# A change to a kernel

A Trainium2 kernel in raw Bass. Each change is traced through the code before it is run; then its result is given, and at the end why.

## The inputs

From the reference program:

~~~python
kernel_name = 'mk_gnn_preln_d1_gnn_r64_9ec9bb'
~~~

The reference program's inputs, by name, type and shape:

~~~text
x: float32 [10000, 512]
src: int32 [5000]
dst: int32 [5000]
L0_gnn_Wp0: float32 [512, 512]
L0_gnn_bp0: float32 [512]
L0_gnn_Wl0: float32 [512, 512]
L0_gnn_bl0: float32 [512]
L0_gnn_Wr0: float32 [512, 512]
L0_gnn_g0: float32 [512]
L0_gnn_be0: float32 [512]
L0_gnn_Wp1: float32 [512, 512]
L0_gnn_bp1: float32 [512]
L0_gnn_Wl1: float32 [512, 512]
L0_gnn_bl1: float32 [512]
L0_gnn_Wr1: float32 [512, 512]
L0_gnn_g1: float32 [512]
L0_gnn_be1: float32 [512]
L0_gnn_Wp2: float32 [512, 512]
L0_gnn_bp2: float32 [512]
L0_gnn_Wl2: float32 [512, 512]
L0_gnn_bl2: float32 [512]
L0_gnn_Wr2: float32 [512, 512]
~~~

## The kernel

This version passes the check below. Parts that the changes do not touch are left out, as marked.

~~~python
from contextlib import ExitStack
import concourse.bass as bass
from concourse import mybir
P = 128
ALU = mybir.AluOpType
ACT = mybir.ActivationFunctionType
F32 = mybir.dt.float32
F32R = mybir.dt.float32r
BF16 = mybir.dt.bfloat16
# ... lines 10 to 19 stand in the diff
def sweep(eng, count, ring, low, high, body):
    first, end = 1 - low // ring, (count - high) // ring
    def written_out(i):
        body(i // ring, i % ring, lambda d: 0 <= i + d < count)
    for i in range(-high, first * ring):
        written_out(i)
    with eng.Fori(first, end) as j:
        for s in range(ring):
            body(j, s, lambda d: True)
    for i in range(end * ring, count - low):
        written_out(i)
def sage_kernel(nc, x_in, src_in, dst_in, weights, out):
    N, D = x_in.shape
    E = src_in.shape[0]
    K = D // P
    NODE_TILES = -(-N // P)
    LAST_ROWS = N - (NODE_TILES - 1) * P
    EDGE_TILES = -(-E // P)
    EDGES = EDGE_TILES * P
    EDGE_ROWS = E // EDGE_TILES
# ... lines 40 to 45 stand in the diff
            return ctx.enter_context(nc.sbuf_tensor(name, shape, dt))
        def sem(name):
            return ctx.enter_context(nc.semaphore(name))
        def sems(name, n):
            return [sem(f"{name}{i}") for i in range(n)]
        node_x = nc.dram_tensor("node_x", [NODE_TILES * P, D], F32).ap()
        edge_table = nc.dram_tensor("edge_table", [EDGES + 1, D], F32).ap()
        bank = [ctx.enter_context(nc.psum_tensor(f"bank{i}", [P, 512], F32)) for i in range(8)]
        stage = {m: sb(f"stage_{m}", [P, K, D], F32) for m in "plr"}
        w_high = {m: sb(f"w_high_{m}", [P, K, D], F32R) for m in "plr"}
        w_low = {m: sb(f"w_low_{m}", [P, K, D], F32R) for m in "plr"}
        bias_stage = {m: sb(f"bias_stage_{m}", [P, D], F32) for m in "pl"}
        bias = {m: sb(f"bias_{m}", [P, D], F32) for m in "pl"}
# ... lines 59 to 63 left out
        below = sb("below", [P, P], F32)
# ... lines 65 to 71 stand in the diff
        digit_b = sb("digit_b", [P, P], BF16)
        ident_b = sb("ident_b", [P, P], BF16)
        dst_i = sb("dst_i", [P, EDGE_TILES], I32)
        src_i = sb("src_i", [P, EDGE_TILES], I32)
        hi_i = sb("hi_i", [P, EDGE_TILES], I32)
        lo_i = sb("lo_i", [P, EDGE_TILES], I32)
# ... lines 78 to 84 stand in the diff
        start = sb("start", [P, P], F32)
# ... lines 86 to 89 left out
        rank_in_tile = sb("rank_in_tile", [P, EDGE_TILES], F32)
        rank_i = sb("rank_i", [P, EDGE_TILES], I32)
        rank_hi = sb("rank_hi", [P, EDGE_TILES], F32)
        rank_lo = sb("rank_lo", [P, EDGE_TILES], F32)
        edge_count = sb("edge_count", [P, EDGE_TILES], F32)
        sorted_dst_i = sb("sorted_dst_i", [P, EDGE_TILES], I32)
        sorted_dst = sb("sorted_dst", [P, EDGE_TILES], F32)
        sorted_hi = sb("sorted_hi", [P, EDGE_TILES], F32)
        sorted_lo = sb("sorted_lo", [P, EDGE_TILES], F32)
        sorted_src = sb("sorted_src", [P, EDGE_TILES], I32)
        sorted_share = sb("sorted_share", [P, EDGE_TILES], F32)
        dst_row = sb("dst_row", [P, 1 + EDGES], F32)
        hot = dst_row[:, 1:1 + EDGES].bitcast(BF16).rearrange("p (a t c) -> p a t c", a=2, c=P)
# ... lines 103 to 108 left out
        same = sb("same", [P, EDGE_RING, P], F32R)
        carries = sb("carries", [P, EDGE_RING, P], F32)
        h_pre = sb("h_pre", [P, D], F32)
        h_high = sb("h_high", [P, D], F32R)
        h_low = sb("h_low", [P, D], F32R)
        agg = sb("agg", [P, EDGE_RING, K, P], F32)
        agg_high = sb("agg_high", [P, K, P], F32R)
        agg_low = sb("agg_low", [P, K, P], F32R)
# ... lines 117 to 122 stand in the diff
                words = ring * width // (2 if dt == BF16 else 1)
                view = flat[:, at:at + words].bitcast(dt)
                views.append(view.rearrange("p (s c) -> p s c", s=ring))
                at += words
# ... lines 127 to 148 stand in the diff
        in_rstd = sb("in_rstd", [P, NODE_RING], F32)
# ... lines 150 to 155 left out
        w_loaded = {m: sem(f"w_loaded_{m}") for m in "plr"}
        bias_loaded = {m: sem(f"bias_loaded_{m}") for m in "pl"}
        affine_loaded = sem("affine_loaded")
        w_high_done = {m: sem(f"w_high_done_{m}") for m in "plr"}
        w_low_done = {m: sem(f"w_low_done_{m}") for m in "plr"}
        shift_done = sem("shift_done")
        bias_product = {m: sem(f"bias_product_{m}") for m in "pl"}
        bias_done = {m: sem(f"bias_done_{m}") for m in "pl"}
# ... lines 164 to 169 stand in the diff
        hot_done = sem("hot_done")
        counted = sem("counted")
        prep = sem("prep")
        prep_pe = sem("prep_pe")
        lookup_counts = sem("lookup_counts")
        diag_done = sem("diag_done")
        row_done = sem("row_done")
        hot_t_done = sem("hot_t_done")
        in_tile_done = sem("in_tile_done")
        table_copied = sem("table_copied")
        table_added = sem("table_added")
# ... lines 181 to 189 stand in the diff
        srow_done = sem("srow_done")
        srow_copied = sem("srow_copied")
        owner_ready = sem("owner_ready")
        e_idx = sem("e_idx")
        e_gathered = sems("e_gathered", EDGE_RING)
# ... lines 195 to 203 left out
        e_agg = sem("e_agg")
# ... lines 205 to 233 left out
        def reach(eng, s, value):
            if not isinstance(value, int) or value > 0:
                eng.wait_ge(s, value)
        class Phase:
            def __init__(self, l, count, ring):
                self.l, self.count, self.ring = l, count, ring
            def at(self, j, s, d):
                return j * self.ring + (s + d), (s + d) % self.ring, j + (s + d) // self.ring
            def tiles(self, t):
                return t + (self.l * self.count + 1)
# ... lines 244 to 249 stand in the diff
            return Phase(l, NODE_TILES, NODE_RING)
        def all_edge_rows_stored(eng, l):
            for s in range(EDGE_RING):
                eng.wait_ge(e_stored[s], DMA * (l + 1) * (-(-(EDGE_TILES - s) // EDGE_RING)))
# ... lines 254 to 258 left out
        def _(sp):
# ... lines 260 to 291 left out
            for l in range(LAYERS):
# ... lines 293 to 311 left out
                def move_nodes(j, s, alive):
# ... lines 313 to 318 left out
                    if alive(-2):
                        t, slot, turn = ph.at(j, s, -2)
                        last = isinstance(t, int) and t == NODE_TILES - 1 and l == LAYERS - 1
# ... lines 322 to 325 left out
                    if l == LAYERS - 1 and alive(3):
                        t, slot, turn = ph.at(j, s, 3)
                        rows = P if not isinstance(t, int) or t < NODE_TILES - 1 else LAST_ROWS
                        if not isinstance(t, int) or t >= NODE_RING:
                            sp.wait_ge(n_out, ph.tiles(t - NODE_RING))
                        sp.dma_start(residual[0:rows, slot, :], x_in[bass.ds(t * P, rows), :]
# ... lines 332 to 337 stand in the diff
        def _(pool):
            def triangle(buf, compare, sign=1):
                nc.gpsimd.affine_select(out=buf[:], in_=ones[:], compare_op=compare, fill=0.0, base=0,
                                        pattern=[[sign, P]], channel_multiplier=-sign).then_inc(consts, 1)
            nc.gpsimd.memset(dst_i[:], PAD_NODE).then_inc(pads_done, 1)
            nc.gpsimd.memset(src_i[:], 0).then_inc(pads_done, 1)
            nc.gpsimd.memset(ones[:], 1.0).then_inc(memset_done, 1)
            pool.wait_ge(memset_done, 1)
            triangle(ident, ALU.is_equal)
            triangle(below, ALU.is_gt, -1)
            triangle(above, ALU.is_gt)
            triangle(upto, ALU.is_ge)
            nc.gpsimd.iota(column_no[:], pattern=[[1, P]], base=0, channel_multiplier=0,
# ... lines 351 to 373 stand in the diff
                        return j + (s + d) // ring, (s + d) % ring, j * ring + (s + d)
# ... lines 375 to 424 left out
        def _(pe):
            def split_product(psum, a_high, a_low, m):
                for k in range(K):
                    nc.tensor.matmul(psum, a_low[:, k, :], w_high[m][:, k, :], start=(k == 0), stop=False)
                    nc.tensor.matmul(psum, a_high[:, k, :], w_low[m][:, k, :], start=False, stop=False)
                    last = nc.tensor.matmul(psum, a_high[:, k, :], w_high[m][:, k, :],
                                            start=False, stop=(k == K - 1))
                return last
            def shift_product(m, of, l):
# ... lines 434 to 437 left out
                for k in range(K):
                    last = nc.tensor.matmul(bank[6 if m == "p" else 7][:], shift_cols[:, k, :],
# ... lines 440 to 459 stand in the diff
            nc.tensor.matmul(bank[3][:, 0:P], count_lh[:], above[:], start=True, stop=True
                             ).then_inc(prep_pe, 1)
            pe.wait_ge(prep, 6)
# ... lines 463 to 465 left out
            nc.tensor.matmul(bank[5][:, 0:P], ident[:], start[:], start=True, stop=False,
# ... lines 467 to 519 stand in the diff
                    pe.wait_ge(n_summed, NODE_TILES * l)
                    shift_product("p", "p", l)
# ... lines 522 to 528 stand in the diff
                            pe.wait_ge(in_s_done, t + 1)
                        else:
                            pe.wait_ge(e_gathered[slot], ph.slot(slot, turn))
                        reach(pe, e_xt_low, ph.tiles(t - EDGE_BANKS))
                        for k in range(K):
                            last = nc.tensor.transpose(bank[slot % EDGE_BANKS][:, k * P:(k + 1) * P],
                                                       gathered[:, slot, k * P:(k + 1) * P], ident[:])
                        last.then_inc(e_turned, 1)
                    if alive(-2):
                        t, slot, turn = ph.at(j, s, -2)
                        pe.wait_ge(e_agg_low, ph.tiles(t))
                        reach(pe, e_scaled, ph.tiles(t - EDGE_BANKS))
                        split_product(bank[6 + slot % EDGE_BANKS][:], agg_high, agg_low, "l").then_inc(e_product, 1)
                    if alive(-1):
# ... lines 543 to 554 stand in the diff
                        t, slot, turn = ph.at(j, s, 0)
                        pe.wait_ge(e_xt_low, ph.tiles(t))
# ... lines 557 to 563 stand in the diff
                    if alive(2):
# ... lines 565 to 569 left out
                        reach(pe, n_xt_low, ph.tiles(t - NODE_RING))
                        for k in range(K):
                            last = nc.tensor.transpose(bank[slot][:, k * P:(k + 1) * P],
# ... lines 573 to 582 left out
        def _(act):
            act.wait_ge(consts, CONSTS)
            def high_of(m, l, k):
                act.wait_ge(w_loaded[m], DMA * (l + 1))
                if l and m != "l":
                    act.wait_ge(affine_loaded, 2 * DMA * l)
                    scale = gain[:, k:k + 1]
                else:
                    scale = 1.0
                nc.scalar.activation(w_high[m][:, k, :], stage[m][:, k, :], ACT.Identity, scale=scale
                                     ).then_inc(w_high_done[m], 1)
            for m in "plr":
                for k in range(K):
                    high_of(m, 0, k)
            for m in "pl":
                act.wait_ge(bias_loaded[m], DMA)
                nc.scalar.activation(bias[m][:], bias_stage[m][:], ACT.Identity).then_inc(bias_done[m], 1)
# ... lines 600 to 639 stand in the diff
                                     bias=eps[:]).then_inc(in_s_std, 1)
            def in_centre(t, base, slot, buf):
                act.wait_ge(in_s_off, t + (base + 1))
                nc.scalar.activation(buf[:, slot, :], buf[:, slot, :], ACT.Identity,
                                     bias=in_off[:, slot:slot + 1]).then_inc(in_s_done, 1)
            for l in range(LAYERS):
# ... lines 646 to 649 left out
                def edge_step(j, s, alive):
# ... lines 651 to 662 left out
                    if alive(-2):
# ... lines 664 to 666 left out
                        nc.scalar.activation(edge_out[:, slot, :], bank[6 + slot % EDGE_BANKS][:], ACT.Identity,
                                             scale=sorted_share[:, bass.ds(t, 1)]).then_inc(e_scaled, 1)
                    if alive(-1):
                        t, slot, turn = ph.at(j, s, -1)
                        act.wait_ge(e_agg, ph.tiles(t))
                        reach(act, e_product, ph.tiles(t - 1))
                        nc.scalar.activation(agg_high[:], agg[:, slot], ACT.Identity).then_inc(e_agg_high, 1)
                    if alive(0):
                        t, slot, turn = ph.at(j, s, 0)
# ... lines 676 to 684 stand in the diff
                def node_step(j, s, alive):
                    if alive(2):
                        t, slot, turn = ph.at(j, s, 2)
                        act.wait_ge(n_turned, ph.tiles(t))
                        reach(act, n_product, ph.tiles(t - NODE_RING))
# ... lines 690 to 717 left out
        def _(dve):
# ... lines 719 to 728 left out
            def shifted_bias(m, l):
                dve.wait_ge(bias_loaded[m], DMA * (l + 1))
                dve.wait_ge(bias_product[m], l)
                V.tensor_tensor(bias[m][:], bank[6 if m == "p" else 7][:], bias_stage[m][:], ALU.add
                                ).then_inc(bias_done[m], 1)
            dve.wait_ge(graph_loaded, 2 * DMA)
            V.tensor_scalar(hi_i[:], dst_i[:], 7, None, ALU.arith_shift_right).then_inc(digits, 1)
            V.tensor_scalar(lo_i[:], dst_i[:], 127, None, ALU.bitwise_and).then_inc(digits, 1)
            V.tensor_copy(dst_f[:], dst_i[:]).then_inc(digits, 1)
            dve.wait_ge(digits, 4)
# ... lines 739 to 752 stand in the diff
            dve.wait_ge(prep, 2)
            V.tensor_reduce(tile_start[:], bank[2][:, 0:P], mybir.AxisListType.X, ALU.add).then_inc(prep, 1)
            V.tensor_reduce(column_total[:], count_hl[:], mybir.AxisListType.X, ALU.add).then_inc(prep, 1)
            dve.wait_ge(prep, 4)
            V.tensor_scalar(start[:], bank[3][:, 0:P], tile_start[:], None, ALU.add).then_inc(prep, 1)
            V.tensor_scalar(total_cols[:], ones[:], column_total[:], None, ALU.mult).then_inc(prep, 1)
            for s in range(RANK_RING):
                V.tensor_scalar(lookup[:, s, P:2 * P], count_hl[:], -float(HALF), None, ALU.add).then_inc(lookup_counts, 1)
            dve.wait_ge(prep_pe, 3)
            V.tensor_scalar(has_edges[:], count_lh[:], 0.0, None, ALU.is_gt).then_inc(prep, 1)
            V.tensor_scalar(owner_f[:], bank[4][:, 0:P], -1.0 - BIAS_ROW, None, ALU.add).then_inc(prep, 1)
            dve.wait_ge(prep, 8)
# ... lines 765 to 798 stand in the diff
            dve.wait_ge(rank_digits, 4)
# ... lines 800 to 821 stand in the diff
            V.tensor_copy(sorted_dst[:], field[1]).then_inc(sorted_copied, 1)
            V.reciprocal(sorted_share[:], field[2]).then_inc(sorted_copied, 1)
            dve.wait_ge(sorted_copied, 3)
            V.tensor_scalar(hi_i[:], sorted_dst_i[:], 7, None, ALU.arith_shift_right).then_inc(sorted_copied, 1)
            V.tensor_scalar(lo_i[:], sorted_dst_i[:], 127, None, ALU.bitwise_and).then_inc(sorted_copied, 1)
            dve.wait_ge(sorted_copied, 5)
# ... lines 828 to 846 stand in the diff
                V.bn_aggr(out_mean[:, slot, :], in_s[:, slot, :]).then_inc(done, 1)
# ... lines 848 to 862 left out
            for l in range(LAYERS):
                if l:
# ... lines 865 to 870 stand in the diff
                        in_scale(t, 0, slot)
# ... lines 872 to 877 stand in the diff
                                        ALU.is_equal).then_inc(e_masks, 1)
# ... lines 879 to 885 left out
                    if alive(1):
# ... lines 887 to 890 left out
                        xt_low_of(l, slot, slot % EDGE_BANKS).then_inc(e_xt_low, 1)
# ... lines 892 to 896 left out
                    if alive(-1):
# ... lines 898 to 904 stand in the diff
                            dve.wait_ge(e_masks, ph.tiles(t))
                            for k in range(K):
# ... lines 907 to 913 stand in the diff
                                        ).then_inc(e_agg_low, 1)
                    if alive(0):
                        t, slot, turn = ph.at(j, s, 0)
                        dve.wait_ge(e_projected, ph.tiles(t))
                        reach(dve, e_h_low, ph.tiles(t - 1))
                        if l == 0:
                            dve.wait_ge(in_s_rstd, t + 1)
                            last = V.scalar_tensor_tensor(
                                out=h_pre[:], in0=bank[2 + slot % EDGE_BANKS][:], scalar=in_rstd[:, slot:slot + 1],
                                in1=bias["p"][:], op0=ALU.mult, op1=ALU.add)
                        else:
                            last = V.tensor_tensor(h_pre[:], bank[2 + slot % EDGE_BANKS][:], bias["p"][:], ALU.add)
# ... lines 926 to 1025 left out
        return nc.dram_tensor(name, a.shape, mybir.dt.from_np(a.dtype), kind="ExternalInput").ap()
# ... lines 1027 to 1045 left out
~~~

## The check

Each version is built for the chip and then run in the instruction-level simulator with its race detector on. The run must end, and the outputs must be finite and agree with the reference within bounds. A version can fail by a data race, a semaphore race, a deadlock, NaN or inf, wrong values, a read of memory that it has not written, or a refusal by the build. The simulator fills memory that was never written with NaN and refuses most reads of bytes that still belong to an earlier tile.

## Change 1, to the kernel above

~~~diff
--- before.py
+++ after.py
@@ -10,10 +10,12 @@
 I32 = mybir.dt.int32
 EPS = 1e-5
 LAYERS = 3
-CONSTS = 14
+CONSTS = 12
 DMA = 16
 RANK_RING = 4
 RANK_BANKS = 2
+CHUNK = 4
+CHUNKS = 2
 EDGE_RING = 4
 EDGE_BANKS = 2
 NODE_RING = 4
@@ -40,6 +42,9 @@
     PAD_NODE = NODE_TILES * P
     BIAS_ROW = EDGES
     HALF = EDGES // 2
+    STEP = CHUNK * CHUNKS
+    STEPS = EDGE_TILES // STEP
+    assert EDGE_TILES % STEP == 0
     assert D == 512 and EDGE_ROWS * EDGE_TILES == E and EDGE_ROWS <= P and NODE_TILES < P and HALF < 4096
     with ExitStack() as ctx:
         def sb(name, shape, dt):
@@ -65,7 +70,6 @@
         above = sb("above", [P, P], F32)
         upto = sb("upto", [P, P], F32)
         column_no = sb("column_no", [P, P], F32)
-        column_no_b = sb("column_no_b", [P, P], BF16)
         partition_no = sb("partition_no", [P, 1], F32)
         eps = sb("eps", [P, 1], F32)
         ones_b = sb("ones_b", [P, P], BF16)
@@ -78,7 +82,7 @@
         dst_f = sb("dst_f", [P, EDGE_TILES], F32)
         hi_f = sb("hi_f", [P, EDGE_TILES], F32)
         lo_f = sb("lo_f", [P, EDGE_TILES], F32)
-        src_f = sb("src_f", [P, EDGE_TILES], F32)
+        edge_values = sb("edge_values", [P, EDGE_TILES, 3], F32)
         count_lh = sb("count_lh", [P, P], F32)
         count_hl = sb("count_hl", [P, P], F32)
         minus_half = sb("minus_half", [P, 1], F32)
@@ -117,6 +121,11 @@
         edge_out = sb("edge_out", [P, EDGE_RING, D], F32)
         xt_high = sb("xt_high", [P, NODE_RING, K, P], F32R)
         xt_low = sb("xt_low", [P, NODE_RING, K, P], F32R)
+        x_tile = sb("x_tile", [P, NODE_RING, D], F32)
+        residual = sb("residual", [P, NODE_RING, D], F32)
+        owner_idx = sb("owner_idx", [P, NODE_RING], I32)
+        edge_row = sb("edge_row", [P, NODE_RING, D], F32)
+        y = sb("y", [P, NODE_RING, D], F32)
         def carve(buf, shapes):
             flat, at, views = buf[:].rearrange(buf_axes[len(buf[:].shape)]), 0, []
             for ring, width, dt in shapes:
@@ -127,22 +136,17 @@
             assert at <= EDGE_RING * D
             return views
         buf_axes = {3: "p a b -> p (a b)", 4: "p a b c -> p (a b c)"}
-        diag_hi, diag_lo, unused = carve(edge_out, [
-            (RANK_RING, P, BF16),
-            (RANK_RING, P, BF16),
+        diag_hi, diag_lo, unused = carve(y, [
+            (STEP, P, BF16),
+            (STEP, P, BF16),
             (3 * RANK_RING, P, BF16)])
         hot_t, lookup = carve(xt_high, [
             (RANK_RING, P, F32R),
             (RANK_RING, 2 * P, F32R)])
-        place, place_tile, placed = carve(agg, [
-            (RANK_RING, P, F32),
-            (RANK_RING, EDGE_TILES, F32),
-            (RANK_RING, 3 * EDGE_TILES, F32)])
-        x_tile = sb("x_tile", [P, NODE_RING, D], F32)
-        residual = sb("residual", [P, NODE_RING, D], F32)
-        owner_idx = sb("owner_idx", [P, NODE_RING], I32)
-        edge_row = sb("edge_row", [P, NODE_RING, D], F32)
-        y = sb("y", [P, NODE_RING, D], F32)
+        place, = carve(agg, [(STEP, P, F32)])
+        place_tile, placed = carve(edge_out, [
+            (STEP, EDGE_TILES, F32),
+            (STEP, 3 * EDGE_TILES, F32)])
         in_stats = sb("in_stats", [P, NODE_RING, 6], F32)
         in_mean = sb("in_mean", [P, NODE_RING, 2], F32)
         in_std = sb("in_std", [P, NODE_RING], F32)
@@ -164,6 +168,7 @@
         bias_stored = sem("bias_stored")
         consts = sem("consts")
         memset_done = sem("memset_done")
+        rows_cleared = sem("rows_cleared")
         pads_done = sem("pads_done")
         graph_loaded = sem("graph_loaded")
         digits = sem("digits")
@@ -181,9 +186,9 @@
         looked_up = sem("looked_up")
         rank_read = sem("rank_read")
         rank_digits = sem("rank_digits")
-        place_done = sem("place_done")
+        place_tile_done = sem("place_tile_done")
         placed_done = sem("placed_done")
-        sorted_tile = sem("sorted_tile")
+        sorted_chunk = sem("sorted_chunk")
         sorted_copied = sem("sorted_copied")
         sorted_ready = sem("sorted_ready")
         sdiag_done = sem("sdiag_done")
@@ -244,6 +249,10 @@
             def slot(self, slot, turn):
                 per_layer = -(-(self.count - slot) // self.ring)
                 return turn * DMA + (self.l * per_layer + 1) * DMA
+        def over_tiles(row, count=CHUNK):
+            return row.rearrange("p (t c) -> p t c", t=1).to_broadcast([P, count, row.shape[1]])
+        def over_columns(values, columns=P):
+            return values.rearrange("p (t c) -> p t c", c=1).to_broadcast([P, values.shape[1], columns])
         def edges(l):
             return Phase(l, EDGE_TILES, EDGE_RING)
         def nodes(l):
@@ -332,6 +341,8 @@
                                      ).then_inc(n_residual[slot], DMA)
                 if l:
                     all_nodes_stored(sp, l - 1)
+                else:
+                    sp.wait_ge(rows_cleared, 2)
                 sweep(sp, NODE_TILES, NODE_RING, -2, 5, move_nodes)
             all_nodes_stored(sp, LAYERS - 1)
         @block.gpsimd
@@ -351,23 +362,41 @@
                            allow_small_or_imprecise_dtypes=True).then_inc(consts, 1)
             nc.gpsimd.iota(partition_no[:], pattern=[[1, 1]], base=0, channel_multiplier=1,
                            allow_small_or_imprecise_dtypes=True).then_inc(consts, 1)
-            pool.wait_ge(consts, 5)
-            nc.gpsimd.tensor_copy(column_no_b[:], column_no[:]).then_inc(consts, 1)
             nc.gpsimd.memset(eps[:], EPS).then_inc(consts, 1)
             nc.gpsimd.memset(ones_b[:], 1.0).then_inc(consts, 1)
             nc.gpsimd.memset(digit_b[:], float(P)).then_inc(consts, 1)
+            nc.gpsimd.memset(minus_half[:], -float(HALF)).then_inc(consts, 1)
             nc.gpsimd.memset(ident_b[:], 0.0).then_inc(memset_done, 1)
             pool.wait_ge(memset_done, 2)
             nc.gpsimd.affine_select(out=ident_b[:], in_=ident_b[:], compare_op=ALU.not_equal, fill=1.0, base=0,
                                     pattern=[[1, P]], channel_multiplier=-1).then_inc(consts, 1)
             nc.gpsimd.memset(minus_half[:], -float(HALF)).then_inc(consts, 1)
-            nc.gpsimd.memset(x_tile[:], 0.0).then_inc(consts, 1)
-            nc.gpsimd.memset(residual[:], 0.0).then_inc(consts, 1)
-            for m in "plr":
+            pool.wait_ge(digits, 5)
+            pool.wait_ge(consts, CONSTS)
+            def diagonals(j, c, first):
+                chunk, slots = j * CHUNKS + c, slice(c * CHUNK, (c + 1) * CHUNK)
+                tiles = bass.ds(chunk * CHUNK, CHUNK)
+                if not first:
+                    pool.wait_ge(row_done, (chunk - (CHUNKS - 1)) * CHUNK)
+                for diag, digit in ((diag_hi, hi_f), (diag_lo, lo_f)):
+                    last = nc.gpsimd.tensor_tensor(diag[:, slots, :], over_tiles(ident_b[:]),
+                                                   over_columns(digit[:, tiles]), ALU.mult)
+                last.then_inc(diag_done, 1)
+            def low_halves(m):
                 for k in range(K):
                     pool.wait_ge(w_high_done[m], k + 1)
                     nc.gpsimd.tensor_tensor(w_low[m][:, k, :], stage[m][:, k, :], w_high[m][:, k, :].bitcast(F32),
                                             ALU.subtract).then_inc(w_low_done[m], 1)
+            for c in range(CHUNKS):
+                diagonals(0, c, True)
+            low_halves("p")
+            low_halves("l")
+            with pool.Fori(1, STEPS) as j:
+                for c in range(CHUNKS):
+                    diagonals(j, c, False)
+            low_halves("r")
+            nc.gpsimd.memset(x_tile[:], 0.0).then_inc(rows_cleared, 1)
+            nc.gpsimd.memset(residual[:], 0.0).then_inc(rows_cleared, 1)
             def indexed(count, ring, ahead, low, copy, issue, also=None):
                 def step(j, s, alive):
                     def tile(d):
@@ -440,20 +469,23 @@
                                             stage[of][:, k, :], start=(k == 0), stop=(k == K - 1))
                 last.then_inc(bias_product[m], 1)
             pe.wait_ge(consts, CONSTS)
-            def count_tile(t, first, last):
-                pe.wait_ge(hot_done, t + 1)
-                hot_hi, hot_lo = (hot[:, a, bass.ds(t, 1), :].rearrange("p t c -> p (t c)") for a in range(2))
-                nc.tensor.matmul(bank[0][:, 0:P], hot_lo, hot_hi, start=first, stop=last, skip_group_check=True)
-                nc.tensor.matmul(bank[1][:, 0:P], hot_hi, hot_lo, start=first, stop=last, skip_group_check=True
-                                 ).then_inc(counted, 1)
-            count_tile(0, True, False)
-            for t in range(1, RANK_RING):
-                count_tile(t, False, False)
-            with pe.Fori(1, EDGE_TILES // RANK_RING - 1) as j:
-                for s in range(RANK_RING):
-                    count_tile(j * RANK_RING + s, False, False)
-            for t in range(EDGE_TILES - RANK_RING, EDGE_TILES):
-                count_tile(t, False, t == EDGE_TILES - 1)
+            def count_chunk(chunk, first, last):
+                pe.wait_ge(hot_done, chunk + 1)
+                for i in range(CHUNK):
+                    t = bass.ds(chunk * CHUNK + i, 1)
+                    hot_hi, hot_lo = (hot[:, a, t, :].rearrange("p t c -> p (t c)") for a in range(2))
+                    start, stop = first and i == 0, last and i == CHUNK - 1
+                    nc.tensor.matmul(bank[0][:, 0:P], hot_lo, hot_hi, start=start, stop=stop, skip_group_check=True)
+                    done = nc.tensor.matmul(bank[1][:, 0:P], hot_hi, hot_lo, start=start, stop=stop,
+                                            skip_group_check=True)
+                done.then_inc(counted, 1)
+            for c in range(CHUNKS):
+                count_chunk(c, c == 0, False)
+            with pe.Fori(1, STEPS - 1) as j:
+                for c in range(CHUNKS):
+                    count_chunk(j * CHUNKS + c, False, False)
+            for c in range(CHUNKS):
+                count_chunk((STEPS - 1) * CHUNKS + c, False, c == CHUNKS - 1)
             pe.wait_ge(prep, 2)
             nc.tensor.matmul(bank[2][:, 0:P], above[:], count_hl[:], start=True, stop=True
                              ).then_inc(prep_pe, 1)
@@ -467,53 +499,44 @@
                              skip_group_check=True).then_inc(table_added, 1)
             def rank_step(j, s, alive):
                 if alive(1):
-                    t, slot = j * RANK_RING + (s + 1), (s + 1) % RANK_RING
-                    pe.wait_ge(diag_done, t + 1)
+                    t, slot = j * STEP + (s + 1), (s + 1) % STEP
+                    if slot % CHUNK == 0:
+                        pe.wait_ge(diag_done, j * CHUNKS + ((s + 1) // CHUNK + 1))
                     reach(pe, in_tile_done, t - 1)
+                    reach(pe, hot_t_done, t - 1)
                     row = bank[slot % RANK_BANKS]
+                    hot_hi = hot[:, 0, bass.ds(t, 1), :].rearrange("p t c -> p (t c)")
                     nc.tensor.matmul(row[:, 0:P], ones_b[:], diag_lo[:, slot, :], start=True, stop=False)
                     nc.tensor.matmul(row[:, 0:P], digit_b[:], diag_hi[:, slot, :], start=False, stop=True)
-                    nc.tensor.matmul(row[:, P:2 * P], ones_b[:], diag_hi[:, slot, :], start=True,
-                                     stop=True).then_inc(row_done, 1)
+                    nc.tensor.matmul(row[:, P:2 * P], hot_hi, ident_b[:], start=True, stop=True
+                                     ).then_inc(row_done, 1)
                 if alive(0):
-                    t, slot = j * RANK_RING + s, s
+                    t, slot = j * STEP + s, s % RANK_RING
+                    pe.wait_ge(table_copied, t + 1)
+                    hot_hi, hot_lo = (hot[:, a, bass.ds(t, 1), :].rearrange("p t c -> p (t c)") for a in range(2))
+                    nc.tensor.matmul(bank[5][:, 0:P], hot_hi, hot_lo, start=False,
+                                     stop=False, skip_group_check=True).then_inc(table_added, 1)
                     pe.wait_ge(hot_t_done, t + 1)
-                    pe.wait_ge(table_copied, t + 1)
                     reach(pe, rank_read, t - 1)
                     nc.tensor.matmul(bank[2 + slot % RANK_BANKS][:, 0:2 * P], hot_t[:, slot, :],
                                      lookup[:, slot, :], start=True, stop=True
                                      ).then_inc(looked_up, 1)
-                    hot_hi, hot_lo = (hot[:, a, bass.ds(t, 1), :].rearrange("p t c -> p (t c)") for a in range(2))
-                    nc.tensor.matmul(bank[5][:, 0:P], hot_hi, hot_lo, start=False,
-                                     stop=False, skip_group_check=True).then_inc(table_added, 1)
-            sweep(pe, EDGE_TILES, RANK_RING, 0, 1, rank_step)
-            def sort_tile(j, s, first, last):
-                t = j * RANK_RING + s
-                pe.wait_ge(place_done, t + 1)
-                pe.wait_ge(placed_done, t + 1)
-                nc.tensor.matmul(bank[4][:, 0:3 * EDGE_TILES], place[:, s, :],
-                                 placed[:, s, :], start=first, stop=last,
-                                 skip_group_check=True).then_inc(sorted_tile, 1)
-            for s in range(RANK_RING):
-                sort_tile(0, s, s == 0, False)
-            with pe.Fori(1, EDGE_TILES // RANK_RING - 1) as j:
-                for s in range(RANK_RING):
-                    sort_tile(j, s, False, False)
-            for s in range(RANK_RING):
-                sort_tile(EDGE_TILES // RANK_RING - 1, s, False, s == RANK_RING - 1)
-            def spread_tile(j, s, first):
-                t = j * RANK_RING + s
-                pe.wait_ge(sdiag_done, t + 1)
-                if not first or s >= RANK_BANKS:
-                    pe.wait_ge(srow_copied, t - 1)
-                nc.tensor.matmul(bank[6 + s % RANK_BANKS][:, 0:P], ones_b[:], diag_lo[:, s, :], start=True, stop=False)
-                nc.tensor.matmul(bank[6 + s % RANK_BANKS][:, 0:P], digit_b[:], diag_hi[:, s, :], start=False, stop=True
-                                 ).then_inc(srow_done, 1)
-            for s in range(RANK_RING):
-                spread_tile(0, s, True)
-            with pe.Fori(1, EDGE_TILES // RANK_RING) as j:
-                for s in range(RANK_RING):
-                    spread_tile(j, s, False)
+            sweep(pe, EDGE_TILES, STEP, 0, 1, rank_step)
+            def sort_chunk(j, c, first, last):
+                pe.wait_ge(placed_done, j * CHUNKS + (c + 1))
+                for i in range(CHUNK):
+                    slot = c * CHUNK + i
+                    done = nc.tensor.matmul(bank[4][:, 0:3 * EDGE_TILES], place[:, slot, :], placed[:, slot, :],
+                                            start=first and i == 0, stop=last and i == CHUNK - 1,
+                                            skip_group_check=True)
+                done.then_inc(sorted_chunk, 1)
+            for c in range(CHUNKS):
+                sort_chunk(0, c, c == 0, False)
+            with pe.Fori(1, STEPS - 1) as j:
+                for c in range(CHUNKS):
+                    sort_chunk(j, c, False, False)
+            for c in range(CHUNKS):
+                sort_chunk(STEPS - 1, c, False, c == CHUNKS - 1)
             for l in range(LAYERS):
                 ph = edges(l)
                 if l:
@@ -522,7 +545,17 @@
                     shift_product("l", "r", l)
                 for m in "pl":
                     pe.wait_ge(w_low_done[m], K * (l + 1))
+                def sum_bank(slot):
+                    return bank[4 if l == 0 else 4 + slot % EDGE_BANKS]
                 def edge_step(j, s, alive):
+                    if l == 0 and alive(2):
+                        t, slot, turn = ph.at(j, s, 2)
+                        pe.wait_ge(sdiag_done, t + 1)
+                        reach(pe, srow_copied, t - (EDGE_RING - 1))
+                        cols = slice(slot * P, (slot + 1) * P)
+                        nc.tensor.matmul(bank[5][:, cols], ones_b[:], diag_lo[:, slot, :], start=True, stop=False)
+                        nc.tensor.matmul(bank[5][:, cols], digit_b[:], diag_hi[:, slot, :], start=False, stop=True
+                                         ).then_inc(srow_done, 1)
                     if alive(1):
                         t, slot, turn = ph.at(j, s, 1)
                         if l == 0:
@@ -543,12 +576,12 @@
                         t, slot, turn = ph.at(j, s, -1)
                         pe.wait_ge(e_masks, ph.tiles(t))
                         pe.wait_ge(e_h_low, ph.tiles(t))
-                        reach(pe, e_agg, ph.tiles(t - EDGE_BANKS))
+                        reach(pe, e_agg, ph.tiles(t - (1 if l == 0 else EDGE_BANKS)))
                         for k in range(K):
                             cols = slice(k * P, (k + 1) * P)
-                            nc.tensor.matmul(bank[4 + slot % EDGE_BANKS][:, cols], h_low[:, cols], same[:, slot, :],
+                            nc.tensor.matmul(sum_bank(slot)[:, cols], h_low[:, cols], same[:, slot, :],
                                              start=True, stop=False)
-                            last = nc.tensor.matmul(bank[4 + slot % EDGE_BANKS][:, cols], h_high[:, cols],
+                            last = nc.tensor.matmul(sum_bank(slot)[:, cols], h_high[:, cols],
                                                     same[:, slot, :], start=False, stop=True)
                         last.then_inc(e_summed, 1)
                     if alive(0):
@@ -557,7 +590,7 @@
                         reach(pe, e_h_pre, ph.tiles(t - EDGE_BANKS))
                         split_product(bank[2 + slot % EDGE_BANKS][:], xt_high[:, slot], xt_low[:, slot], "p"
                                       ).then_inc(e_projected, 1)
-                sweep(pe, EDGE_TILES, EDGE_RING, -2, 1, edge_step)
+                sweep(pe, EDGE_TILES, EDGE_RING, -2, 2 if l == 0 else 1, edge_step)
                 ph = nodes(l)
                 pe.wait_ge(w_low_done["r"], K * (l + 1))
                 def node_step(j, s, alive):
@@ -600,40 +633,20 @@
             act.wait_ge(digits, 6)
             act.wait_ge(lookup_counts, RANK_RING)
             def rank_step(j, s, alive):
-                if alive(2):
-                    t, slot = j * RANK_RING + (s + 2), (s + 2) % RANK_RING
-                    reach(act, row_done, t - (RANK_RING - 1))
-                    nc.scalar.activation(diag_hi[:, slot, :], ident_b[:], ACT.Identity, scale=hi_f[:, bass.ds(t, 1)])
-                    nc.scalar.activation(diag_lo[:, slot, :], ident_b[:], ACT.Identity, scale=lo_f[:, bass.ds(t, 1)]
-                                         ).then_inc(diag_done, 1)
                 if alive(0):
-                    t, slot = j * RANK_RING + s, s
+                    t, slot = j * STEP + s, s % RANK_RING
                     act.wait_ge(table_added, t + 1)
                     reach(act, looked_up, t - (RANK_RING - 1))
                     nc.scalar.activation(lookup[:, slot, 0:P], bank[5][:, 0:P], ACT.Identity, bias=minus_half[:]
                                          ).then_inc(table_copied, 1)
-            sweep(act, EDGE_TILES, RANK_RING, 0, 2, rank_step)
-            def bring(j, s, first):
-                t = j * RANK_RING + s
-                act.wait_ge(place_done, t + 1)
-                if not first:
-                    act.wait_ge(sorted_tile, t - (RANK_RING - 1))
-                for i, values in ((1, dst_f), (2, edge_count)):
-                    last = nc.scalar.activation(placed[:, s, i * EDGE_TILES:(i + 1) * EDGE_TILES], place_tile[:, s, :], ACT.Identity,
-                                                scale=values[:, bass.ds(t, 1)])
-                last.then_inc(placed_done, 1)
-            for s in range(RANK_RING):
-                bring(0, s, True)
-            with act.Fori(1, EDGE_TILES // RANK_RING) as j:
-                for s in range(RANK_RING):
-                    bring(j, s, False)
-            def copy_row(t, bank_no):
-                act.wait_ge(srow_done, t + 1)
-                nc.scalar.activation(dst_row[:, bass.ds(t * P + 1, P)], bank[bank_no][:, 0:P], ACT.Identity
-                                     ).then_inc(srow_copied, 1)
-            with act.Fori(0, EDGE_TILES // RANK_RING) as j:
-                for s in range(RANK_RING):
-                    copy_row(j * RANK_RING + s, 6 + s % RANK_BANKS)
+                if alive(1):
+                    t, slot = j * STEP + (s + 1), (s + 1) % RANK_RING
+                    act.wait_ge(row_done, t + 1)
+                    reach(act, looked_up, t - (RANK_RING - 1))
+                    nc.scalar.activation(hot_t[:, slot, :], bank[slot % RANK_BANKS][:, P:2 * P], ACT.Identity
+                                         ).then_inc(hot_t_done, 1)
+            sweep(act, EDGE_TILES, STEP, 0, 1, rank_step)
+            act.wait_ge(sorted_copied, 7)
             def in_std_of(t, base, slot):
                 act.wait_ge(in_s_mean, t + (base + 1))
                 nc.scalar.activation(in_std[:, slot:slot + 1], in_mean[:, slot, 1:2], ACT.Sqrt,
@@ -676,9 +689,21 @@
                         act.wait_ge(e_h_pre, ph.tiles(t))
                         reach(act, e_summed, ph.tiles(t - 1))
                         nc.scalar.activation(h_high[:], h_pre[:], ACT.Relu).then_inc(e_h_high, 1)
+                    if l == 0 and alive(1):
+                        t, slot, turn = ph.at(j, s, 1)
+                        act.wait_ge(srow_done, t + 1)
+                        nc.scalar.activation(dst_row[:, bass.ds(t * P + 1, P)], bank[5][:, slot * P:(slot + 1) * P],
+                                             ACT.Identity).then_inc(srow_copied, 1)
+                    if l == 0 and alive(3):
+                        t, slot, turn = ph.at(j, s, 3)
+                        reach(act, srow_done, t - (EDGE_RING - 1))
+                        nc.scalar.activation(diag_hi[:, slot, :], ident_b[:], ACT.Identity,
+                                             scale=sorted_hi[:, bass.ds(t, 1)])
+                        nc.scalar.activation(diag_lo[:, slot, :], ident_b[:], ACT.Identity,
+                                             scale=sorted_lo[:, bass.ds(t, 1)]).then_inc(sdiag_done, 1)
                     if l and isinstance(j, int) and 0 <= j * EDGE_RING + s < K:
                         high_of("r", l, j * EDGE_RING + s)
-                sweep(act, EDGE_TILES, EDGE_RING, -2, 2 if l == 0 else 1, edge_step)
+                sweep(act, EDGE_TILES, EDGE_RING, -2, 3 if l == 0 else 1, edge_step)
                 act.wait_ge(e_projected, EDGE_TILES * (l + 1))
                 act.wait_ge(e_product, EDGE_TILES * (l + 1))
                 ph = nodes(l)
@@ -739,14 +764,14 @@
             V.tensor_copy(hi_f[:], hi_i[:]).then_inc(digits, 1)
             V.tensor_copy(lo_f[:], lo_i[:]).then_inc(digits, 1)
             dve.wait_ge(digits, 6)
-            with dve.Fori(0, EDGE_TILES // RANK_RING) as j:
-                for s in range(RANK_RING):
-                    t = bass.ds(j * RANK_RING + s, 1)
+            with dve.Fori(0, STEPS) as j:
+                for c in range(CHUNKS):
+                    t = bass.ds(j * STEP + c * CHUNK, CHUNK)
                     for a, digit in enumerate((hi_f, lo_f)):
-                        last = V.tensor_scalar(hot[:, a, t, :].rearrange("p t c -> p (t c)"), column_no_b[:],
-                                               digit[:, t], None, ALU.is_equal)
+                        last = V.tensor_tensor(hot[:, a, t, :], over_tiles(column_no[:]), over_columns(digit[:, t]),
+                                               ALU.is_equal)
                     last.then_inc(hot_done, 1)
-            dve.wait_ge(counted, EDGE_TILES)
+            dve.wait_ge(counted, STEPS * CHUNKS)
             V.tensor_copy(count_lh[:], bank[0][:, 0:P]).then_inc(prep, 1)
             V.tensor_copy(count_hl[:], bank[1][:, 0:P]).then_inc(prep, 1)
             dve.wait_ge(prep_pe, 2)
@@ -765,34 +790,33 @@
             V.tensor_tensor(owner_f2[:], owner_f[:], has_edges[:], ALU.mult).then_inc(prep, 1)
             dve.wait_ge(prep, 9)
             V.tensor_scalar(owner[:], owner_f2[:], float(BIAS_ROW), None, ALU.add).then_inc(owner_ready, 1)
-            V.tensor_copy(src_f[:], src_i[:]).then_inc(prep, 1)
+            V.tensor_copy(edge_values[:, :, 0], src_i[:]).then_inc(prep, 1)
+            V.tensor_copy(edge_values[:, :, 1], dst_f[:]).then_inc(prep, 1)
             def rank_step(j, s, alive):
                 if alive(1):
-                    t, slot = j * RANK_RING + (s + 1), (s + 1) % RANK_RING
-                    col = bass.ds(t, 1)
+                    t, slot = j * STEP + (s + 1), (s + 1) % RANK_RING
                     dve.wait_ge(row_done, t + 1)
-                    reach(dve, looked_up, t - (RANK_RING - 1))
-                    V.tensor_scalar(hot_t[:, slot, :], bank[slot % RANK_BANKS][:, P:2 * P], partition_no[:], None,
-                                    ALU.is_equal).then_inc(hot_t_done, 1)
-                    V.scalar_tensor_tensor(out=unused[:, slot, :], in0=bank[slot % RANK_BANKS][:, 0:P], scalar=dst_f[:, col],
-                                           in1=below[:], op0=ALU.is_equal, op1=ALU.mult,
-                                           accum_out=rank_in_tile[:, col]).then_inc(in_tile_done, 1)
+                    V.scalar_tensor_tensor(out=unused[:, slot, :], in0=bank[slot % RANK_BANKS][:, 0:P],
+                                           scalar=dst_f[:, bass.ds(t, 1)], in1=below[:], op0=ALU.is_equal,
+                                           op1=ALU.mult, accum_out=rank_in_tile[:, bass.ds(t, 1)]
+                                           ).then_inc(in_tile_done, 1)
                 if alive(0):
-                    t, slot = j * RANK_RING + s, s
+                    t, slot = j * STEP + s, s % RANK_RING
                     col = bass.ds(t, 1)
                     dve.wait_ge(looked_up, t + 1)
                     for i, found in enumerate((rank_start, edge_count)):
                         last = V.scalar_tensor_tensor(
-                            out=unused[:, (1 + i) * RANK_RING + slot, :], in0=bank[2 + slot % RANK_BANKS][:, i * P:(i + 1) * P], scalar=1.0,
+                            out=unused[:, (1 + i) * RANK_RING + slot, :],
+                            in0=bank[2 + slot % RANK_BANKS][:, i * P:(i + 1) * P], scalar=1.0,
                             in1=hot[:, 1, col, :].rearrange("p t c -> p (t c)"), op0=ALU.mult, op1=ALU.mult,
                             accum_out=found[:, col])
                     last.then_inc(rank_read, 1)
-            sweep(dve, EDGE_TILES, RANK_RING, 0, 1, rank_step)
+            sweep(dve, EDGE_TILES, STEP, 0, 1, rank_step)
             dve.wait_ge(rank_read, EDGE_TILES)
-            dve.wait_ge(prep, 10)
+            dve.wait_ge(prep, 11)
             V.scalar_tensor_tensor(out=rank_i[:], in0=rank_start[:], scalar=float(HALF), in1=rank_in_tile[:],
                                    op0=ALU.add, op1=ALU.add).then_inc(rank_digits, 1)
-            V.tensor_scalar(edge_count[:], edge_count[:], float(HALF), None, ALU.add).then_inc(rank_digits, 1)
+            V.tensor_scalar(edge_values[:, :, 2], edge_count[:], float(HALF), None, ALU.add).then_inc(rank_digits, 1)
             dve.wait_ge(rank_digits, 2)
             V.tensor_scalar(hi_i[:], rank_i[:], 7, None, ALU.arith_shift_right).then_inc(rank_digits, 1)
             V.tensor_scalar(lo_i[:], rank_i[:], 127, None, ALU.bitwise_and).then_inc(rank_digits, 1)
@@ -800,22 +824,28 @@
             V.tensor_copy(rank_hi[:], hi_i[:]).then_inc(rank_digits, 1)
             V.tensor_copy(rank_lo[:], lo_i[:]).then_inc(rank_digits, 1)
             dve.wait_ge(rank_digits, 6)
-            def find_place(j, s, first):
-                t = j * RANK_RING + s
+            def bring(j, c, first):
+                chunk, slots = j * CHUNKS + c, slice(c * CHUNK, (c + 1) * CHUNK)
+                t = bass.ds(j * STEP + c * CHUNK, CHUNK)
                 if not first:
-                    dve.wait_ge(sorted_tile, t - (RANK_RING - 1))
-                V.tensor_scalar(placed[:, s, 0:EDGE_TILES], column_no[:, 0:EDGE_TILES], rank_hi[:, bass.ds(t, 1)],
-                                src_f[:, bass.ds(t, 1)], ALU.is_equal, ALU.mult)
-                V.tensor_scalar(place_tile[:, s, :], column_no[:, 0:EDGE_TILES], rank_hi[:, bass.ds(t, 1)], None,
+                    dve.wait_ge(sorted_chunk, chunk - (CHUNKS - 1))
+                V.tensor_tensor(place_tile[:, slots, :], over_tiles(column_no[:, 0:EDGE_TILES]),
+                                over_columns(rank_hi[:, t], EDGE_TILES), ALU.is_equal).then_inc(place_tile_done, 1)
+                V.tensor_tensor(place[:, slots, :], over_tiles(column_no[:]), over_columns(rank_lo[:, t]),
                                 ALU.is_equal)
-                V.tensor_scalar(place[:, s, :], column_no[:], rank_lo[:, bass.ds(t, 1)], None, ALU.is_equal
-                                ).then_inc(place_done, 1)
-            for s in range(RANK_RING):
-                find_place(0, s, True)
-            with dve.Fori(1, EDGE_TILES // RANK_RING) as j:
-                for s in range(RANK_RING):
-                    find_place(j, s, False)
-            dve.wait_ge(sorted_tile, EDGE_TILES)
+                dve.wait_ge(place_tile_done, chunk + 1)
+                V.tensor_tensor(
+                    placed[:, slots, :].rearrange("p t (v c) -> p t v c", v=3),
+                    place_tile[:, slots, :].rearrange("p t (v c) -> p t v c", v=1)
+                    .to_broadcast([P, CHUNK, 3, EDGE_TILES]),
+                    edge_values[:, t, :].rearrange("p t (v c) -> p t v c", c=1)
+                    .to_broadcast([P, CHUNK, 3, EDGE_TILES]), ALU.mult).then_inc(placed_done, 1)
+            for c in range(CHUNKS):
+                bring(0, c, True)
+            with dve.Fori(1, STEPS) as j:
+                for c in range(CHUNKS):
+                    bring(j, c, False)
+            dve.wait_ge(sorted_chunk, STEPS * CHUNKS)
             field = [bank[4][:, i * EDGE_TILES:(i + 1) * EDGE_TILES] for i in range(3)]
             V.tensor_copy(sorted_src[:], field[0]).then_inc(sorted_ready, 1)
             V.tensor_copy(sorted_dst_i[:], field[1]).then_inc(sorted_copied, 1)
@@ -828,19 +858,6 @@
             V.tensor_copy(sorted_hi[:], hi_i[:]).then_inc(sorted_copied, 1)
             V.tensor_copy(sorted_lo[:], lo_i[:]).then_inc(sorted_copied, 1)
             dve.wait_ge(sorted_copied, 7)
-            def spread(j, s, first):
-                t = j * RANK_RING + s
-                if not first:
-                    dve.wait_ge(srow_done, t - (RANK_RING - 1))
-                for buf, digit in ((diag_hi, sorted_hi), (diag_lo, sorted_lo)):
-                    last = V.tensor_scalar(buf[:, s, :], ident_b[:], digit[:, bass.ds(t, 1)], None, ALU.mult)
-                last.then_inc(sdiag_done, 1)
-            for s in range(RANK_RING):
-                spread(0, s, True)
-            with dve.Fori(1, EDGE_TILES // RANK_RING) as j:
-                for s in range(RANK_RING):
-                    spread(j, s, False)
-            dve.wait_ge(srow_copied, EDGE_TILES)
             def stats(buf, out_stats, slot, done):
                 V.bn_stats(out_stats[:, slot, :], buf[:, slot, :]).then_inc(done, 1)
             def moments(out_mean, in_s, slot, done):
@@ -865,6 +882,8 @@
                     shifted_bias("l", l)
                     shifted_bias("p", l)
                 ph = edges(l)
+                def sum_bank(slot):
+                    return bank[4 if l == 0 else 4 + slot % EDGE_BANKS]
                 def edge_step(j, s, alive):
                     if l == 0 and alive(1):
                         t, slot, turn = ph.at(j, s, 1)
@@ -872,6 +891,8 @@
                     if alive(0):
                         t, slot, turn = ph.at(j, s, 0)
                         reach(dve, e_summed, ph.tiles(t - EDGE_RING))
+                        if l == 0:
+                            dve.wait_ge(srow_copied, t + 1)
                         row = dst_row[:, bass.ds(t * P + 1, P)]
                         V.tensor_scalar(same[:, slot, :], row, sorted_dst[:, bass.ds(t, 1)], None, ALU.is_equal)
                         V.tensor_scalar(carries[:, slot, :], row, dst_row[:, bass.ds(t * P, 1)], None,
@@ -898,7 +919,7 @@
                         t, slot, turn = ph.at(j, s, -1)
                         dve.wait_ge(e_summed, ph.tiles(t))
                         if isinstance(t, int) and t == 0:
-                            V.tensor_copy(agg[:, slot].rearrange("p k m -> p (k m)"), bank[4 + slot % EDGE_BANKS][:]
+                            V.tensor_copy(agg[:, slot].rearrange("p k m -> p (k m)"), sum_bank(slot)[:]
                                           ).then_inc(e_agg, 1)
                         else:
                             dve.wait_ge(e_agg, ph.tiles(t - 1))
@@ -907,7 +928,7 @@
                                 last = V.scalar_tensor_tensor(
                                     out=agg[:, slot, k, :], in0=carries[:, slot, :],
                                     scalar=agg[:, (slot - 1) % EDGE_RING, k, P - 1:P],
-                                    in1=bank[4 + slot % EDGE_BANKS][:, k * P:(k + 1) * P], op0=ALU.mult, op1=ALU.add)
+                                    in1=sum_bank(slot)[:, k * P:(k + 1) * P], op0=ALU.mult, op1=ALU.add)
                             last.then_inc(e_agg, 1)
                         dve.wait_ge(e_agg_high, ph.tiles(t))
                         V.tensor_tensor(agg_low[:], agg[:, slot], agg_high[:].bitcast(F32), ALU.subtract
~~~

### Trace

1. Inventory, in diff order.
- Constants: CONSTS 14 to 12; CHUNK 4, CHUNKS 2, STEP 8, and STEPS with a divisibility assert.
- Buffers: column_no_b is dropped and src_f becomes edge_values [P, EDGE_TILES, 3]. diag_hi, diag_lo and unused move into y, place into agg, and place_tile and placed into edge_out.
- Semaphores: rows_cleared, place_tile_done and sorted_chunk are new.
- SP: waits rows_cleared 2 at layer 0.
- Pool: new constant list, diagonals on Pool, w_low split around them, x_tile and residual memsets last.
- PE: chunked count; rank rows now hold a transposed hot_hi; chunked sort; srow matmuls enter the layer 0 edge sweep on bank 5; sums use bank 4 there.
- ACT: loses diagonals, bring and copy_row, gains hot_t, and takes srow copies and sorted diagonals into edge_step.
- DVE: chunked hot, edge_values, bring; spread removed; waits srow_copied per tile.

2. Does consts reach 12? Four triangles give 4, column_no 5, partition_no 6, eps 7, ones_b 8, digit_b 9, the new minus_half 10, ident_b 11, the retained minus_half memset 12. The count matches. minus_half is written twice with the same value by Pool. Between the writes stands `pool.wait_ge(memset_done, 2)`, whose second increment comes from the ident_b memset issued after the first minus_half. That wait covers the first write, and readers wait for 12, so the double write is harmless.

3. Do the carved views fit in 2048 words? In y: 8*128/2 = 512, again 512, and 12*128/2 = 768, total 1792. In agg: 8*128 = 1024. In edge_out: 8*ET + 24*ET = 32*ET, and HALF < 4096 gives ET < 64, so under 2048. y is now declared above the carve.

4. Pool's new reads. `diagonals(0, 0, True)` reads hi_f[:, 0:4] and then lo_f[:, 0:4]. The waits in front are `pool.wait_ge(digits, 5)` and `pool.wait_ge(consts, CONSTS)`. What has happened at digits 5? DVE increments on hi_i, lo_i and dst_f, then executes `dve.wait_ge(digits, 4)`. The fourth increment lies in a part left out, but that wait fixes the count at 4 or more before hi_f. Then `V.tensor_copy(hi_f[:], hi_i[:]).then_inc(digits, 1)` gives 5 and `V.tensor_copy(lo_f[:], lo_i[:]).then_inc(digits, 1)` gives 6. DVE itself waits 6 before using both, and ACT, the former reader for the diagonals, waited `act.wait_ge(digits, 6)`.

5. Can another wait cover lo_f? consts is incremented by Pool itself in the printed lines. For first=True no row_done wait is made. The first `diag_lo` product therefore reads lo_f with nothing after hi_f's completion ordering it against the DVE write. The same holds for chunk 1 (c=1, columns 4 to 7). low_halves waits on ACT's w_high_done, after both chunks. From j=1 a row_done wait appears, but PE's path to row_done runs through DVE work after digits 6, so only the two first chunks are exposed. On a timeline the diag_hi product of 4*128 elements probably lasts longer than the short lo_f copy, so the bytes read would usually be right; the access pair is still unordered.

6. Pool's ring afterwards: chunk 2 waits row_done (2-1)*4 = 4, so tiles 0 to 3 are consumed before slots 0 to 3 are rewritten. Chunk 3 waits 8. PE waits diag_done chunk+1 at slots 0 and 4. This part is sound.

7. Count phase: DVE increments hot_done once per chunk, PE waits chunk+1, and counted ends at STEPS*2, which DVE awaits. start is true only for chunk 0, i=0.

8. Rank row: PE tile t waits in_tile_done t-1 and hot_t_done t-1, so both readers of tile t-2 have left that bank. hot_t slot reuse waits looked_up t-3. Yet who may touch bank[slot % 2] together? ACT reads columns P:2P and DVE reads 0:P, each after only `row_done, t + 1`. The Trainium skill's page "PSUM — Partial Sum Buffer" states that two engines on one bank and quadrant collide even for two reads, at disjoint columns. Before the change DVE did both reads. This is a second hazard of the same class; whether the detector counts read against read is not shown.

9. Rank cycle check: ACT at step i copies the table for tile i, then hot_t for i+1. PE at i issues row i+1, adds tile i to bank 5, then looks up tile i after hot_t_done i+1, which ACT supplied at step i-1. No cycle appears.

10. Sort: DVE bring for chunk 2 waits sorted_chunk 1, which frees slots 0 to 3. place_tile is awaited through place_tile_done chunk+1, and place precedes placed_done in queue order. edge_values columns 0 and 1 raise prep to 11, awaited; column 2 is covered by the rank_digits waits. ACT overwrites edge_out only after sorted_copied 7.

11. Layer 0 edges: ACT at i=-3 writes diagonals for tile 0, PE at i=-2 consumes them, ACT at i=-1 copies the row, and DVE at i=0 waits srow_copied 1. For tile 4, ACT waits srow_done 1 and PE waits srow_copied 1, so slot 0 is free. The order progresses. PE's wait srow_copied t - 3 alone would let it write one column block of bank 5 while ACT reads another, but `sdiag_done` and `e_turned` order the two.

12. x_tile and residual: SP waits rows_cleared 2 before the layer 0 node sweep, and Pool reaches those memsets after w_high_done for "r", which ACT produces at its start. That closes the moved memsets.

13. Weighing: no deadlock or space fault was found. The lo_f write by DVE against the Pool read is unordered on every schedule and comes early, before the same-bank overlap of step 8. The forecast is a data race reported on lo_f.

Verdict before the run: it fails with a data race (chance of passing: 4 in 100).

### Result

The version failed with a data race.

~~~text
RaceCondition: Single-core race (core 0)
READ(lo_f) without proper synchronization with prior op WRITE(lo_f) which is DVE instruction #6, but this READ is only synchronized with DVE instructions through #5.
Prior Instruction I-7360 : DVE TensorCopy out=[dt.float32@lo_f_set:[[40, 128], [1, 40]]] in=[dt.int32@lo_i_set:[[40, 128], [1, 40]]]  update:S[digits]++1
Current Instruction I-844 :  PL TensorTensor out=[dt.bfloat16@y_set+1024:[[4096, 128], [1, 512]]] in=[dt.bfloat16@ident_b_set:[[128, 128], [0, 4], [1, 128]], dt.float32@lo_f_set:[[40, 128], [1, 4], [0, 128]]] op=AluOpType.mult  update:S[diag_done]++1
~~~

## Trying a fix

Steps 4 and 5 found this: the Pool TensorTensor I-844 reads lo_f under a wait that reaches only DVE instruction #5, while I-7360 is #6 and supplies the sixth digits increment. A repair can make Pool wait for 6, once, before both first diagonal chunks.

~~~diff
--- before.py
+++ after.py
@@ -372,5 +372,5 @@
                                     pattern=[[1, P]], channel_multiplier=-1).then_inc(consts, 1)
             nc.gpsimd.memset(minus_half[:], -float(HALF)).then_inc(consts, 1)
-            pool.wait_ge(digits, 5)
+            pool.wait_ge(digits, 6)
             pool.wait_ge(consts, CONSTS)
             def diagonals(j, c, first):
~~~

A digits count of 6 means that both hi_f and lo_f are complete, so every diagonal product becomes ordered after its inputs. DVE reaches that count without anything from Pool's later work, and ACT already waits for it, so no cycle arises. The remaining risk is a fault hidden until now: the shared row banks read by ACT and DVE. The ring counts otherwise agree, which favours a pass. Chance of passing: 84 in 100.

The patched version failed with a data race.

~~~text
PsumBankConflict: PSUM bank conflict (core 0): DVE READ(bank0) and the earlier Activation READ(bank0) both use PSUM bank 0, partitions 0-31, and nothing orders them: the earlier instruction is Activation instruction #15 and engine DVE is only synchronized with Activation instructions through #0. Two engines may not access one 2048-byte PSUM bank within the same 32-partition quadrant at the same time, reads included and whether or not their bytes overlap (here partitions 0-127 on Activation and 0-127 on DVE): the bank is one single-ported RAM per partition and the hardware does not arbitrate. On trn2 the NEFF runs to completion and NRT reports TRAINIUM_NC_ERROR_TYPE_PSUM_COLLISION (NRT_EXEC_COMPLETED_WITH_ERR, code 1004), a colliding read can return corrupted data and a colliding Activation or DVE write is mostly dropped; measured for every pairing of a PE write, an Activation read or write and a DVE read or write in one block, clean across quadrants and across banks. Order the two with a semaphore wait, or put them on different banks. (neuron-cc's scheduler fences such pairs, in a pa
~~~

### A second try, on top of the first

The run shows that the lo_f race is gone and that a fault it hid now appears, the one step 8 traced: ACT and DVE both read bank 0. For each tile both wait only for row_done, ACT for columns P:2 * P and DVE for 0:P. Serial access or separate banks would do; in the rank phase no printed line uses banks 6 and 7, so the transposed row can move there, still guarded by hot_t_done. Step 11 names bank 5: PE's wait srow_copied t - 3 alone would let it write one block while ACT reads another. There PE can wait for t copies. At the head of PE's step that wait would deadlock, because ACT copies after e_h_pre, which needs that step's e_projected; the block must follow the projection.

~~~diff
--- before.py
+++ after.py
@@ -509,5 +509,5 @@
                     nc.tensor.matmul(row[:, 0:P], ones_b[:], diag_lo[:, slot, :], start=True, stop=False)
                     nc.tensor.matmul(row[:, 0:P], digit_b[:], diag_hi[:, slot, :], start=False, stop=True)
-                    nc.tensor.matmul(row[:, P:2 * P], hot_hi, ident_b[:], start=True, stop=True
+                    nc.tensor.matmul(bank[6 + slot % RANK_BANKS][:, P:2 * P], hot_hi, ident_b[:], start=True, stop=True
                                      ).then_inc(row_done, 1)
                 if alive(0):
@@ -549,12 +549,4 @@
                     return bank[4 if l == 0 else 4 + slot % EDGE_BANKS]
                 def edge_step(j, s, alive):
-                    if l == 0 and alive(2):
-                        t, slot, turn = ph.at(j, s, 2)
-                        pe.wait_ge(sdiag_done, t + 1)
-                        reach(pe, srow_copied, t - (EDGE_RING - 1))
-                        cols = slice(slot * P, (slot + 1) * P)
-                        nc.tensor.matmul(bank[5][:, cols], ones_b[:], diag_lo[:, slot, :], start=True, stop=False)
-                        nc.tensor.matmul(bank[5][:, cols], digit_b[:], diag_hi[:, slot, :], start=False, stop=True
-                                         ).then_inc(srow_done, 1)
                     if alive(1):
                         t, slot, turn = ph.at(j, s, 1)
@@ -591,4 +583,12 @@
                         split_product(bank[2 + slot % EDGE_BANKS][:], xt_high[:, slot], xt_low[:, slot], "p"
                                       ).then_inc(e_projected, 1)
+                    if l == 0 and alive(2):
+                        t, slot, turn = ph.at(j, s, 2)
+                        pe.wait_ge(sdiag_done, t + 1)
+                        reach(pe, srow_copied, t)
+                        cols = slice(slot * P, (slot + 1) * P)
+                        nc.tensor.matmul(bank[5][:, cols], ones_b[:], diag_lo[:, slot, :], start=True, stop=False)
+                        nc.tensor.matmul(bank[5][:, cols], digit_b[:], diag_hi[:, slot, :], start=False, stop=True
+                                         ).then_inc(srow_done, 1)
                 sweep(pe, EDGE_TILES, EDGE_RING, -2, 2 if l == 0 else 1, edge_step)
                 ph = nodes(l)
@@ -644,5 +644,5 @@
                     act.wait_ge(row_done, t + 1)
                     reach(act, looked_up, t - (RANK_RING - 1))
-                    nc.scalar.activation(hot_t[:, slot, :], bank[slot % RANK_BANKS][:, P:2 * P], ACT.Identity
+                    nc.scalar.activation(hot_t[:, slot, :], bank[6 + slot % RANK_BANKS][:, P:2 * P], ACT.Identity
                                          ).then_inc(hot_t_done, 1)
             sweep(act, EDGE_TILES, STEP, 0, 1, rank_step)
~~~

In the rank phase ACT reads only banks 5 to 7 and DVE only 0 to 3, and PE still waits for each reader. At layer 0, PE writes row i + 2 after ACT copied row i + 1 in its step i, whose inputs PE has by then issued, so the order progresses. The main risk is a dependence in a left-out line that closes a cycle with the later srow block, or a further hidden bank conflict; both seem less likely than a pass. Chance of passing: 80 in 100.

The patched version passed the check.

The lo_f race and the bank 0 conflict are gone. The bank 5 hunk was not run alone, so it is unproven; nothing was run on a chip. The patch also makes PE wait for ACT's previous row copy. "both wait only for row_done" is false: ACT also has `reach(act, looked_up, t - (RANK_RING - 1))`. "the block must follow the projection" is too strong: an earlier ACT copy would break the cycle too.

## Why change 1 failed

The rule for the first fault comes from the code's semaphore counts: a reader on another engine must wait for the count that the write it needs produces, or be ordered after that write by another wait. The original kernel read lo_f for these diagonals on ACT, behind `act.wait_ge(digits, 6)`. Moving the work to Pool replaced that wait with one a count short.

The second fault has another rule, stated by the second message and by the Trainium skill's PSUM page: two engines on one bank and quadrant must be ordered, reads and disjoint columns included. Before the change DVE made both reads of a row bank, so its own queue kept them apart. In bank 5 the same rule applies between PE's write and ACT's read.

A chip is exposed too. The Trainium skill's architecture overview says that engines run in parallel and synchronize only through semaphores, so Pool may read stale lo_f and build wrong diagonals. The diag_hi product in front may usually hide it (not run).

The trace in hindsight. Steps 4 and 5 decided the first result, and step 8 found the fault that the first try uncovered. Step 8 left open whether the detector counts read against read; the run of the first try shows that it does.

Two phrases are false. Step 1 says that place moves into agg, but the earlier version already carved it from agg; it only grows from RANK_RING to STEP slots, and nothing rests on it. Step 8 says "each after only `row_done, t + 1`". ACT also waits for looked_up, which does not order it against DVE's read of the same tile, so the hazard stands.

The patched version does not have the same-bank overlap of step 8. No run reported one in bank 5, which step 11 names. Step 4's fourth digits increment is in lines left out, but `dve.wait_ge(digits, 4)` fixes the count.

To carry over. When work moves to another engine, carry over every wait of the old engine that the work needs and no other wait on the new engine implies, and for each operand count the semaphore value its own writer produces: with hi_f at 5 and lo_f at 6, a wait of 5 covers only the first. Check too which PSUM banks the new engine now shares: reads that one queue kept apart need an order, separate banks or separate 32-partition quadrants.
